# A change to a kernel

A Trainium2 kernel in raw Bass. Each change is traced through the code before it is run; then its result is given, and at the end why.

## The inputs

The reference program's inputs, by name, type and shape:

~~~text
x: float32 [32, 32, 512]
condB_coeff: float32 [32]
itok_B_0_15: int32 [32]
mask_Bx4096x4096_ik1: int32 [32, 512, 512]
L0_cond_W: float32 [512, 512]
L0_cond_b: float32 [512]
L1_cond_weights: float32 [16, 32, 32]
~~~

## The kernel

This version passes the check below.

~~~python
from contextlib import ExitStack
import concourse.bass as bass
from concourse import mybir
F32 = mybir.dt.float32
I32 = mybir.dt.int32
ALU = mybir.AluOpType
ACT = mybir.ActivationFunctionType
AX_X = mybir.AxisListType.X
P = 128
def cond_resid_kernel(
    nc: bass.Bass,
    x: bass.AP,
    coeff: bass.AP,
    cond: bass.AP,
    mask: bass.AP,
    W: bass.AP,
    bias: bass.AP,
    weights: bass.AP,
    out: bass.AP,
):
    B, S, D = x.shape
    NCOND, C, _ = weights.shape
    T = D // P
    BG = P // S
    G = B // BG
    SLOTS = 2 * BG
    MIX_FREE = 1
    LAST = G - 1
    HALF = D // 2
    GAP = P // NCOND
    assert S == C == 32 and T == BG == 4 and G % 2 == 0 and B * S == 2 * T * P and 2 * NCOND == C
    x_v = x.rearrange("b s d -> (b s) d").rearrange("(n p r) d -> n p (r d)", n=2, r=T)
    out_v = out.rearrange("(g b) s d -> g (b s) d", b=BG)
    mask_v = mask.rearrange("b (p t) o -> b p (t o)", p=P)
    w_v = W.rearrange("(p q) i -> p q i", q=T)
    cw_v = weights.rearrange("n c d -> n (c d)")
    with ExitStack() as ctx:
        def sb(name, shape, dt=F32):
            return ctx.enter_context(nc.sbuf_tensor(name, shape, dt))
        def pb(name, shape):
            return ctx.enter_context(nc.psum_tensor(name, shape, F32))
        def sem(name):
            return ctx.enter_context(nc.semaphore(name))
        raw = sb("raw", [P, SLOTS, T * D], I32)
        sgn = sb("sgn", [P, BG, T * D])
        x_in = sb("x_in", [P, 2, T * D])
        xT = sb("xT", [P, T, B * S])
        x1 = sb("x1", [P, BG, D])
        y = sb("y", [P, G, D])
        w_in = y[:, 0:T, :]
        cw = y[:, T:T + C * C // D, :].rearrange("n a e -> n (a e)")
        wT = sb("wT", [P, T * D])
        w2 = sb("w2", [P, B, C])
        w2r = sb("w2r", [P, G, BG * C])
        x_now = sb("x_now", [P, BG, T * S])
        w2_now = sb("w2_now", [P, BG * C])
        ident = sb("ident", [P, P])
        ident_c = sb("ident_c", [P, C])
        kq = sb("kq", [P, 1])
        ones = sb("ones", [C, P])
        row = sb("row", [1, 2 * B])
        cond_row = sb("cond_row", [1, B], I32)
        wrap = sb("wrap", [1, 2 * B])
        bias_row = sb("bias_row", [1, D])
        bias_all = sb("bias_all", [P, D])
        twice_c = sb("twice_c", [P, B])
        minus_c = sb("minus_c", [P, B])
        onehot = sb("onehot", [P, T, B])
        acc = [pb(f"acc{n}", [P, D]) for n in range(BG)]
        mix = pb("mix", [P, D])
        spare = pb("spare", [P, D])
        gat = [pb(f"gat{n}", [P, D]) for n in range(2)]
        xtr = [[spare, acc[0], acc[1], acc[2]], [acc[3], spare, acc[0], acc[1]]]
        half_landed = [sem(f"half_landed{n}") for n in range(2)]
        mask_landed = [sem(f"mask_landed{n}") for n in range(SLOTS)]
        w_landed = sem("w_landed")
        x_landed = [sem(f"x_landed{n}") for n in range(2)]
        small_landed = sem("small_landed")
        cw_zero = sem("cw_zero")
        cw_landed = sem("cw_landed")
        ident_zero = sem("ident_zero")
        ident_ready = sem("ident_ready")
        kq_ready = sem("kq_ready")
        ones_ready = sem("ones_ready")
        table_step = sem("table_step")
        row_ready = sem("row_ready")
        bc_done = sem("bc_done")
        bias_done = sem("bias_done")
        bias_ready = sem("bias_ready")
        coeff_ready = sem("coeff_ready")
        onehot_ready = sem("onehot_ready")
        gather_done = sem("gather_done")
        w2_turned = sem("w2_turned")
        w2_ready = sem("w2_ready")
        staged = sem("staged")
        staged_w2 = sem("staged_w2")
        wT_done = sem("wT_done")
        wT_act = sem("wT_act")
        wT_dve = sem("wT_dve")
        xtr_done = sem("xtr_done")
        xT_act = sem("xT_act")
        xT_dve = sem("xT_dve")
        signs = sem("signs")
        acc_done = sem("acc_done")
        x1_ready = sem("x1_ready")
        mix_done = sem("mix_done")
        y_ready = sem("y_ready")
        stored = sem("stored")
        last_stored = sem("last_stored")
        block = ctx.enter_context(nc.Block())
        @block.sync
        def _(sp):
            def load_mask(b):
                if b >= SLOTS:
                    sp.wait_ge(signs, 2 * (b - SLOTS) + 2)
                sp.dma_start(raw[:, b % SLOTS, :], mask_v[b, :, :]).then_inc(mask_landed[b % SLOTS], 16)
            def store(g):
                sp.wait_ge(y_ready, MIX_FREE + g + 1)
                sp.dma_start(out_v[g, :, :], y[:, g, :]).then_inc(stored, 16)
            sp.dma_start(w_in, w_v).then_inc(w_landed, 16)
            sp.dma_start(x_in[:, 0, :], x_v[0, :, :]).then_inc(x_landed[0], 16)
            sp.dma_start(x_in[:, 1, :], x_v[1, :, :]).then_inc(x_landed[1], 16)
            for b in range(B - 1):
                load_mask(b)
            sp.wait_ge(signs, 2 * (B - 1 - SLOTS) + 2)
            for n in range(2):
                lo = 2 * D * n
                sp.dma_start(raw[:, SLOTS - 1, lo:lo + 2 * D], mask_v[B - 1, :, lo:lo + 2 * D])\
                    .then_inc(half_landed[n], 16)
            for g in range(LAST):
                store(g)
            sp.wait_ge(y_ready, MIX_FREE + LAST + 1)
            sp.dma_start(out_v[LAST, 0:P - S, :], y[0:P - S, LAST, :]).then_inc(last_stored, 16)
            sp.wait_ge(y_ready, MIX_FREE + LAST + 2)
            sp.dma_start(out_v[LAST, P - S:P, 0:HALF], y[P - S:P, LAST, 0:HALF]).then_inc(last_stored, 16)
            sp.wait_ge(last_stored, 48)
            sp.wait_ge(stored, 16 * LAST)
        @block.gpsimd
        def _(pool):
            nc.gpsimd.memset(ident[:, :], 0.0).then_inc(ident_zero, 1)
            pool.wait_ge(ident_zero, 1)
            nc.gpsimd.affine_select(out=ident[:, :], in_=ident[:, :], compare_op=ALU.not_equal, fill=1.0,
                                    base=0, pattern=[[-1, P]], channel_multiplier=1).then_inc(ident_ready, 1)
            nc.gpsimd.iota(kq[:, :], [[0, 1]], base=0, channel_multiplier=1,
                           allow_small_or_imprecise_dtypes=True).then_inc(kq_ready, 1)
            pool.wait_ge(table_step, 1)
            pool.wait_ge(w2_turned, 2)
            nc.gpsimd.tensor_tensor(
                w2r[:, :, :].rearrange("p g (b d) -> p g b d", b=BG),
                w2[:, :, :].rearrange("p (g b) d -> p g b d", b=BG),
                ident_c[:, :].unsqueeze(1).unsqueeze(1).to_broadcast([P, G, BG, C]),
                ALU.add).then_inc(w2_ready, 1)
        @block.scalar
        def _(act):
            act.dma_start(cond_row[:, :], cond.unsqueeze(0)).then_inc(small_landed, 16)
            act.dma_start(row[:, B:2 * B], coeff.unsqueeze(0)).then_inc(small_landed, 16)
            act.dma_start(bias_row[:, :], bias.unsqueeze(0)).then_inc(small_landed, 16)
            act.wait_ge(cw_zero, 1)
            act.dma_start(cw[0:P:GAP, :], cw_v).then_inc(cw_landed, 16)
            for t in range(0, T, 2):
                act.wait_ge(wT_done, t + 1)
                nc.scalar.activation(wT[:, D * t:D * t + D], acc[t][:, :], ACT.Copy).then_inc(wT_act, 1)
            def copy_x(n, t):
                act.wait_ge(xtr_done, T * n + t + 1)
                nc.scalar.activation(xT[:, t, D * n:D * n + D], xtr[n][t][:, :], ACT.Copy).then_inc(xT_act, 1)
            for n in range(2):
                copy_x(n, 0)
                copy_x(n, 2)
            act.wait_ge(bias_done, 1)
            nc.scalar.activation(bias_all[:, :], mix[:, :], ACT.Copy).then_inc(bias_ready, 1)
            def stage(b):
                nc.scalar.activation(x_now[:, b % BG, :].rearrange("p (t s) -> p t s", t=T),
                                     xT[:, :, S * b:S * b + S], ACT.Copy).then_inc(staged, 1)
            def evacuate(b):
                g, j = b // BG, b % BG
                act.wait_ge(acc_done, b + 1)
                if j == 0 and g > 0:
                    act.wait_ge(mix_done, g)
                nc.scalar.activation(x1[:, j, :], acc[j][:, :], ACT.Copy).then_inc(x1_ready, 1)
            act.wait_ge(xT_act, 4)
            act.wait_ge(xT_dve, 4)
            for b in range(BG):
                stage(b)
            for b in range(B - 1):
                evacuate(b)
                if b + BG < B:
                    stage(b + BG)
                if b % BG == 0:
                    act.wait_ge(w2_ready, 1)
                    nc.scalar.activation(w2_now[:, :], w2r[:, b // BG, :], ACT.Copy).then_inc(staged_w2, 1)
            act.wait_ge(acc_done, B)
            for lo in (0, HALF):
                nc.scalar.activation(x1[:, BG - 1, lo:lo + HALF], acc[3][:, lo:lo + HALF], ACT.Copy)\
                    .then_inc(x1_ready, 1)
            act.wait_ge(y_ready, MIX_FREE + LAST + 3)
            act.dma_start(out_v[LAST, P - S:P, HALF:D], y[P - S:P, LAST, HALF:D]).then_inc(last_stored, 16)
        @block.vector
        def _(dve):
            nc.vector.nop().then_inc(y_ready, MIX_FREE)
            nc.vector.memset(ones[:, :], 1.0).then_inc(ones_ready, 1)
            nc.vector.memset(cw, 0.0).then_inc(cw_zero, 1)
            dve.wait_ge(ident_ready, 1)
            nc.vector.tensor_reduce(ident_c[:, :], ident[:, :].rearrange("p (k c) -> p c k", c=C),
                                    AX_X, ALU.add).then_inc(table_step, 1)
            dve.wait_ge(small_landed, 48)
            nc.vector.tensor_scalar(wrap[:, 0:B], cond_row[:, :], 0.0, float(NCOND), ALU.is_lt, ALU.mult)\
                .then_inc(table_step, 1)
            dve.wait_ge(table_step, 2)
            nc.vector.tensor_tensor(wrap[:, B:2 * B], cond_row[:, :], wrap[:, 0:B], ALU.add)\
                .then_inc(table_step, 1)
            dve.wait_ge(table_step, 3)
            nc.vector.tensor_scalar(row[:, 0:B], wrap[:, B:2 * B], 0.0, float(NCOND - 1), ALU.max, ALU.min)\
                .then_inc(row_ready, 1)
            def copy_w(t):
                dve.wait_ge(wT_done, t + 1)
                nc.vector.tensor_copy(wT[:, D * t:D * t + D], acc[t][:, :]).then_inc(wT_dve, 1)
            copy_w(1)
            dve.wait_ge(bc_done, 1)
            dve.wait_ge(kq_ready, 1)
            nc.vector.tensor_scalar(onehot[:, :, :], mix[:, 0:B].unsqueeze(1).to_broadcast([P, T, B]),
                                    float(GAP), kq[:, 0:1], ALU.mult, ALU.is_equal).then_inc(onehot_ready, 1)
            nc.vector.tensor_scalar(twice_c[:, :], mix[:, B:2 * B], 2.0, None, ALU.mult).then_inc(coeff_ready, 1)
            nc.vector.tensor_scalar(minus_c[:, :], mix[:, B:2 * B], -1.0, None, ALU.mult).then_inc(coeff_ready, 1)
            copy_w(3)
            def copy_x(n, t):
                dve.wait_ge(xtr_done, T * n + t + 1)
                nc.vector.tensor_copy(xT[:, t, D * n:D * n + D], xtr[n][t][:, :]).then_inc(xT_dve, 1)
            def convert(b):
                dve.wait_ge(mask_landed[b % SLOTS], 16 * (b // SLOTS) + 16)
                if b >= BG:
                    dve.wait_ge(acc_done, b - BG + 1)
                nc.vector.tensor_scalar(sgn[:, b % BG, :], raw[:, b % SLOTS, :], twice_c[:, b:b + 1],
                                        minus_c[:, b:b + 1], ALU.mult, ALU.add).then_inc(signs, 2)
            def convert_half(n):
                lo = 2 * D * n
                dve.wait_ge(half_landed[n], 16)
                dve.wait_ge(acc_done, B - BG)
                nc.vector.tensor_scalar(sgn[:, BG - 1, lo:lo + 2 * D], raw[:, SLOTS - 1, lo:lo + 2 * D],
                                        twice_c[:, B - 1:B], minus_c[:, B - 1:B], ALU.mult, ALU.add)\
                    .then_inc(signs, 1)
            def turn_weights(n):
                dve.wait_ge(gather_done, 1)
                nc.vector.transpose(
                    w2[:, :, n * NCOND:n * NCOND + NCOND].rearrange("p b d -> p d b"),
                    gat[n][:, :].rearrange("p (d c) -> p d c", c=C)).then_inc(w2_turned, 1)
            def finish(g, bank, p0, p1, lo, hi):
                nc.vector.scalar_tensor_tensor(y[p0:p1, g, lo:hi], bias_all[p0:p1, lo:hi],
                                               gat[0][p0:p1, 0:1], bank, ALU.mult, ALU.add).then_inc(y_ready, 1)
            copy_x(0, 1)
            copy_x(0, 3)
            turn_weights(0)
            turn_weights(1)
            copy_x(1, 1)
            copy_x(1, 3)
            dve.wait_ge(coeff_ready, 2)
            for b in range(BG + 1):
                convert(b)
            dve.wait_ge(bias_ready, 1)
            for g in range(LAST):
                convert(BG * g + BG + 1)
                dve.wait_ge(mix_done, g + 1)
                finish(g, mix[:, :], 0, P, 0, D)
                convert(BG * g + BG + 2)
                if g < LAST - 1:
                    convert(BG * g + BG + 3)
                    convert(BG * g + BG + 4)
            convert_half(0)
            convert_half(1)
            dve.wait_ge(mix_done, G)
            finish(LAST, mix[0:P - S, :], 0, P - S, 0, D)
            dve.wait_ge(mix_done, G + 1)
            finish(LAST, acc[0][P - S:P, 0:HALF], P - S, P, 0, HALF)
            dve.wait_ge(mix_done, G + 2)
            finish(LAST, acc[1][P - S:P, 0:HALF], P - S, P, HALF, D)
        @block.tensor
        def _(pe):
            def linear(g, j):
                pe.wait_ge(staged, BG * g + j + 1)
                for t in range(T):
                    nc.tensor.matmul(acc[j][S * t:S * t + S, :], x_now[:, j, S * t:S * t + S],
                                     wT[:, D * t:D * t + D], start=True, stop=False)
            def signed(g, j, half):
                pe.wait_ge(signs, 2 * BG * g + 2 * j + 1 + half)
                for t in range(2 * half, 2 * half + 2):
                    last = nc.tensor.matmul(acc[j][S * t:S * t + S, :], x_now[:, j, S * t:S * t + S],
                                            sgn[:, j, D * t:D * t + D], start=False, stop=True)
                return last
            def sample(g, j):
                linear(g, j)
                signed(g, j, 0)
                signed(g, j, 1).then_inc(acc_done, 1)
            def second(bank, j, lo, w):
                return nc.tensor.matmul(bank[S * j:S * j + S, 0:w], w2_now[:, C * j:C * j + C],
                                        x1[:, j, lo:lo + w], start=True, stop=True)
            def column_sums():
                nc.tensor.matmul(gat[0][:, 0:1], w2_now[0:C, :], ones[0:C, 0:1], start=True, stop=True)
            def transpose_w(t):
                for q in range(T):
                    to = acc[t][:, :].rearrange("p (a q) -> p q a", q=T)[:, q, :]
                    block_w = w_in[:, q, :].rearrange("p (a t) -> p t a", t=T)[:, t, :]
                    if q == t:
                        nc.tensor.matmul(to, block_w, ident[:, :], start=True, stop=False)
                        last = nc.tensor.matmul(to, ident[:, :], ident[:, :], start=False, stop=True)
                    else:
                        last = nc.tensor.transpose(to, block_w, ident[:, :])
                last.then_inc(wT_done, 1)
            def transpose_x(n, t):
                for r in range(T):
                    last = nc.tensor.transpose(xtr[n][t][:, :].rearrange("p (i r) -> p r i", r=T)[:, r, :],
                                               x_in[:, n, D * r:D * r + D].rearrange("p (a t) -> p t a", t=T)[:, t, :],
                                               ident[:, :])
                last.then_inc(xtr_done, 1)
            pe.wait_ge(ident_ready, 1)
            pe.wait_ge(w_landed, 16)
            transpose_w(0)
            transpose_w(1)
            pe.wait_ge(ones_ready, 1)
            pe.wait_ge(row_ready, 1)
            nc.tensor.matmul(mix[:, 0:2 * B], ones[0:1, :], row[:, :], start=True, stop=True).then_inc(bc_done, 1)
            transpose_w(2)
            transpose_w(3)
            pe.wait_ge(x_landed[0], 16)
            transpose_x(0, 0)
            pe.wait_ge(wT_act, 1)
            transpose_x(0, 1)
            pe.wait_ge(wT_dve, 1)
            transpose_x(0, 2)
            pe.wait_ge(wT_act, 2)
            transpose_x(0, 3)
            pe.wait_ge(onehot_ready, 1)
            pe.wait_ge(cw_landed, 16)
            for n in range(2):
                last = nc.tensor.matmul(
                    gat[n][:, :], onehot[:, :, :].rearrange("n t b -> n (t b)"),
                    cw.rearrange("n (c d) -> n d c", c=C)[:, n * NCOND:n * NCOND + NCOND, :],
                    start=True, stop=True)
            last.then_inc(gather_done, 1)
            pe.wait_ge(x_landed[1], 16)
            pe.wait_ge(wT_dve, 2)
            transpose_x(1, 0)
            pe.wait_ge(xT_act, 1)
            transpose_x(1, 1)
            pe.wait_ge(xT_dve, 1)
            transpose_x(1, 2)
            pe.wait_ge(xT_act, 2)
            transpose_x(1, 3)
            pe.wait_ge(coeff_ready, 2)
            nc.tensor.matmul(mix[:, :], ones[0:1, :], bias_row[:, :], start=True, stop=True).then_inc(bias_done, 1)
            for j in range(BG - 1):
                sample(0, j)
            pe.wait_ge(w2_turned, 2)
            with pe.Fori(0, LAST) as g:
                sample(g, BG - 1)
                sample(g + 1, 0)
                pe.wait_ge(staged_w2, g + 1)
                pe.wait_ge(x1_ready, BG * g + BG)
                pe.wait_ge(y_ready, MIX_FREE + g)
                column_sums()
                for j in range(BG):
                    last = second(mix, j, 0, D)
                last.then_inc(mix_done, 1)
                for j in range(1, BG - 1):
                    sample(g + 1, j)
            linear(LAST, BG - 1)
            pe.wait_ge(staged_w2, G)
            pe.wait_ge(y_ready, MIX_FREE + LAST)
            column_sums()
            pe.wait_ge(x1_ready, B - 2)
            for j in range(BG - 2):
                second(mix, j, 0, D)
            signed(LAST, BG - 1, 0)
            pe.wait_ge(x1_ready, B - 1)
            second(mix, BG - 2, 0, D).then_inc(mix_done, 1)
            signed(LAST, BG - 1, 1).then_inc(acc_done, 1)
            for n, (bank, lo) in enumerate([(acc[0], 0), (acc[1], HALF)]):
                pe.wait_ge(x1_ready, B + n)
                second(bank, BG - 1, lo, HALF).then_inc(mix_done, 1)
_INS = ["x", "condB_coeff", "itok_B_0_15", "mask_Bx4096x4096_ik1", "L0_cond_W", "L0_cond_b", "L1_cond_weights"]
def kernel(**inputs):
    import numpy as _np
    import concourse.bacc as _bacc
    from concourse import mybir as _mybir
    from concourse.bass_utils import run_bass_kernel_spmd as _run
    nc = _bacc.Bacc("TRN2", target_bir_lowering=False, num_devices=1)
    arrays, args = {}, []
    for name in _INS:
        a = _np.ascontiguousarray(inputs[name])
        arrays[f"in_{name}_dram"] = a
        args.append(nc.dram_tensor(f"in_{name}_dram", a.shape, _mybir.dt.from_np(a.dtype), kind="ExternalInput").ap())
    out = nc.dram_tensor("out_dram", inputs["x"].shape, _mybir.dt.float32, kind="ExternalOutput").ap()
    cond_resid_kernel(nc, *args, out)
    r = _run(nc, [arrays], core_ids=[0])
    return r.results[0]["out_dram"]
~~~

## The check

Each version is built for the chip and then run in the instruction-level simulator with its race detector on. The run must end, and the outputs must be finite and agree with the reference within bounds. A version can fail by a data race, a semaphore race, a deadlock, NaN or inf, wrong values, a read of memory that it has not written, or a refusal by the build. The simulator fills memory that was never written with NaN and refuses most reads of bytes that still belong to an earlier tile.

## Change 1, to the kernel above

~~~diff
--- before.py
+++ after.py
@@ -24,9 +24,7 @@
     BG = P // S
     G = B // BG
     SLOTS = 2 * BG
-    MIX_FREE = 1
     LAST = G - 1
-    HALF = D // 2
     GAP = P // NCOND
     assert S == C == 32 and T == BG == 4 and G % 2 == 0 and B * S == 2 * T * P and 2 * NCOND == C
     x_v = x.rearrange("b s d -> (b s) d").rearrange("(n p r) d -> n p (r d)", n=2, r=T)
@@ -42,20 +40,19 @@
         def sem(name):
             return ctx.enter_context(nc.semaphore(name))
         raw = sb("raw", [P, SLOTS, T * D], I32)
-        sgn = sb("sgn", [P, BG, T * D])
-        x_in = sb("x_in", [P, 2, T * D])
+        sgn = sb("sgn", [P, SLOTS, T * D])
+        x_in = sgn[:, SLOTS - 2:SLOTS, :]
+        ones_w = sgn[:, 0, :]
         xT = sb("xT", [P, T, B * S])
-        x1 = sb("x1", [P, BG, D])
+        x1 = sb("x1", [P, SLOTS, D])
+        w_in = x1[:, 0:T, :]
+        cw = x1[:, T:T + C * C // D, :].rearrange("n a e -> n (a e)")
         y = sb("y", [P, G, D])
-        w_in = y[:, 0:T, :]
-        cw = y[:, T:T + C * C // D, :].rearrange("n a e -> n (a e)")
-        wT = sb("wT", [P, T * D])
+        wT = sb("wT", [P, T, D])
         w2 = sb("w2", [P, B, C])
-        w2r = sb("w2r", [P, G, BG * C])
-        x_now = sb("x_now", [P, BG, T * S])
-        w2_now = sb("w2_now", [P, BG * C])
+        x_now = sb("x_now", [P, 2, T, P])
+        w2_now = sb("w2_now", [P, 2, BG * C])
         ident = sb("ident", [P, P])
-        ident_c = sb("ident_c", [P, C])
         kq = sb("kq", [P, 1])
         ones = sb("ones", [C, P])
         row = sb("row", [1, 2 * B])
@@ -66,20 +63,21 @@
         twice_c = sb("twice_c", [P, B])
         minus_c = sb("minus_c", [P, B])
         onehot = sb("onehot", [P, T, B])
-        acc = [pb(f"acc{n}", [P, D]) for n in range(BG)]
-        mix = pb("mix", [P, D])
-        spare = pb("spare", [P, D])
-        gat = [pb(f"gat{n}", [P, D]) for n in range(2)]
-        xtr = [[spare, acc[0], acc[1], acc[2]], [acc[3], spare, acc[0], acc[1]]]
+        acc = pb("acc", [P, BG, D])
+        mix = pb("mix", [P, 2, D])
+        gat = pb("gat", [P, 2, D])
+        mask_landed = [sem(f"mask_landed{n}") for n in range(SLOTS)]
         half_landed = [sem(f"half_landed{n}") for n in range(2)]
-        mask_landed = [sem(f"mask_landed{n}") for n in range(SLOTS)]
         w_landed = sem("w_landed")
         x_landed = [sem(f"x_landed{n}") for n in range(2)]
         small_landed = sem("small_landed")
         cw_zero = sem("cw_zero")
         cw_landed = sem("cw_landed")
+        cw_ready = sem("cw_ready")
         ident_zero = sem("ident_zero")
         ident_ready = sem("ident_ready")
+        ones_w_zero = sem("ones_w_zero")
+        ones_w_ready = sem("ones_w_ready")
         kq_ready = sem("kq_ready")
         ones_ready = sem("ones_ready")
         table_step = sem("table_step")
@@ -91,15 +89,12 @@
         onehot_ready = sem("onehot_ready")
         gather_done = sem("gather_done")
         w2_turned = sem("w2_turned")
-        w2_ready = sem("w2_ready")
-        staged = sem("staged")
-        staged_w2 = sem("staged_w2")
         wT_done = sem("wT_done")
-        wT_act = sem("wT_act")
-        wT_dve = sem("wT_dve")
+        wT_ready = sem("wT_ready")
         xtr_done = sem("xtr_done")
         xT_act = sem("xT_act")
         xT_dve = sem("xT_dve")
+        staged = sem("staged")
         signs = sem("signs")
         acc_done = sem("acc_done")
         x1_ready = sem("x1_ready")
@@ -110,30 +105,26 @@
         block = ctx.enter_context(nc.Block())
         @block.sync
         def _(sp):
-            def load_mask(b):
+            sp.dma_start(w_in, w_v).then_inc(w_landed, 16)
+            for n in range(2):
+                sp.dma_start(x_in[:, n, :], x_v[n, :, :]).then_inc(x_landed[n], 16)
+            for b in range(B - 1):
                 if b >= SLOTS:
-                    sp.wait_ge(signs, 2 * (b - SLOTS) + 2)
+                    sp.wait_ge(acc_done, b - SLOTS + 1)
                 sp.dma_start(raw[:, b % SLOTS, :], mask_v[b, :, :]).then_inc(mask_landed[b % SLOTS], 16)
-            def store(g):
-                sp.wait_ge(y_ready, MIX_FREE + g + 1)
-                sp.dma_start(out_v[g, :, :], y[:, g, :]).then_inc(stored, 16)
-            sp.dma_start(w_in, w_v).then_inc(w_landed, 16)
-            sp.dma_start(x_in[:, 0, :], x_v[0, :, :]).then_inc(x_landed[0], 16)
-            sp.dma_start(x_in[:, 1, :], x_v[1, :, :]).then_inc(x_landed[1], 16)
-            for b in range(B - 1):
-                load_mask(b)
-            sp.wait_ge(signs, 2 * (B - 1 - SLOTS) + 2)
+            sp.wait_ge(acc_done, B - SLOTS)
             for n in range(2):
                 lo = 2 * D * n
                 sp.dma_start(raw[:, SLOTS - 1, lo:lo + 2 * D], mask_v[B - 1, :, lo:lo + 2 * D])\
                     .then_inc(half_landed[n], 16)
             for g in range(LAST):
-                store(g)
-            sp.wait_ge(y_ready, MIX_FREE + LAST + 1)
+                sp.wait_ge(y_ready, g + 1)
+                sp.dma_start(out_v[g, :, :], y[:, g, :]).then_inc(stored, 16)
+            sp.wait_ge(y_ready, G)
             sp.dma_start(out_v[LAST, 0:P - S, :], y[0:P - S, LAST, :]).then_inc(last_stored, 16)
-            sp.wait_ge(y_ready, MIX_FREE + LAST + 2)
-            sp.dma_start(out_v[LAST, P - S:P, 0:HALF], y[P - S:P, LAST, 0:HALF]).then_inc(last_stored, 16)
-            sp.wait_ge(last_stored, 48)
+            sp.wait_ge(y_ready, G + 1)
+            sp.dma_start(out_v[LAST, P - S:P, :], y[P - S:P, LAST, :]).then_inc(last_stored, 16)
+            sp.wait_ge(last_stored, 32)
             sp.wait_ge(stored, 16 * LAST)
         @block.gpsimd
         def _(pool):
@@ -141,15 +132,32 @@
             pool.wait_ge(ident_zero, 1)
             nc.gpsimd.affine_select(out=ident[:, :], in_=ident[:, :], compare_op=ALU.not_equal, fill=1.0,
                                     base=0, pattern=[[-1, P]], channel_multiplier=1).then_inc(ident_ready, 1)
+            nc.gpsimd.memset(ones_w, 0.0).then_inc(ones_w_zero, 1)
+            pool.wait_ge(ones_w_zero, 1)
+            ones_tp = ones_w.rearrange("p (t o) -> p t o", t=T)
+            nc.gpsimd.affine_select(out=ones_tp, in_=ones_tp, compare_op=ALU.not_equal, fill=1.0,
+                                    base=0, pattern=[[1, T], [-1, D]], channel_multiplier=T)\
+                .then_inc(ones_w_ready, 1)
             nc.gpsimd.iota(kq[:, :], [[0, 1]], base=0, channel_multiplier=1,
                            allow_small_or_imprecise_dtypes=True).then_inc(kq_ready, 1)
-            pool.wait_ge(table_step, 1)
-            pool.wait_ge(w2_turned, 2)
-            nc.gpsimd.tensor_tensor(
-                w2r[:, :, :].rearrange("p g (b d) -> p g b d", b=BG),
-                w2[:, :, :].rearrange("p (g b) d -> p g b d", b=BG),
-                ident_c[:, :].unsqueeze(1).unsqueeze(1).to_broadcast([P, G, BG, C]),
-                ALU.add).then_inc(w2_ready, 1)
+            pool.wait_ge(cw_landed, 16)
+            nc.gpsimd.tensor_scalar(cw[:, 0:C * C:C + 1], cw[:, 0:C * C:C + 1], 1.0, None, ALU.add)\
+                .then_inc(cw_ready, 1)
+            for g in range(G):
+                if g == 0:
+                    pool.wait_ge(xT_act, 2)
+                elif g == G // 2:
+                    pool.wait_ge(xT_act, 3)
+                    pool.wait_ge(xT_dve, 1)
+                if g >= 2:
+                    pool.wait_ge(mix_done, 2 * g - 2)
+                nc.gpsimd.tensor_copy(x_now[:, g % 2, :, :], xT[:, :, P * g:P * g + P]).then_inc(staged, BG // 2)
+                if g == 0:
+                    pool.wait_ge(w2_turned, 2)
+                if g >= 2:
+                    pool.wait_ge(y_ready, g - 1)
+                nc.gpsimd.tensor_copy(w2_now[:, g % 2, :].rearrange("p (b d) -> p b d", b=BG),
+                                      w2[:, BG * g:BG * g + BG, :]).then_inc(staged, BG // 2)
         @block.scalar
         def _(act):
             act.dma_start(cond_row[:, :], cond.unsqueeze(0)).then_inc(small_landed, 16)
@@ -157,224 +165,160 @@
             act.dma_start(bias_row[:, :], bias.unsqueeze(0)).then_inc(small_landed, 16)
             act.wait_ge(cw_zero, 1)
             act.dma_start(cw[0:P:GAP, :], cw_v).then_inc(cw_landed, 16)
-            for t in range(0, T, 2):
-                act.wait_ge(wT_done, t + 1)
-                nc.scalar.activation(wT[:, D * t:D * t + D], acc[t][:, :], ACT.Copy).then_inc(wT_act, 1)
-            def copy_x(n, t):
-                act.wait_ge(xtr_done, T * n + t + 1)
-                nc.scalar.activation(xT[:, t, D * n:D * n + D], xtr[n][t][:, :], ACT.Copy).then_inc(xT_act, 1)
-            for n in range(2):
-                copy_x(n, 0)
-                copy_x(n, 2)
+            def copy_x(n, t, banks):
+                act.wait_ge(xtr_done, T * n + t + 2)
+                nc.scalar.activation(xT[:, t:t + 2, D * n:D * n + D], banks, ACT.Copy).then_inc(xT_act, 1)
+            copy_x(0, 0, mix[:, :, :])
+            copy_x(0, 2, gat[:, :, :])
+            copy_x(1, 0, acc[:, 0:2, :])
             act.wait_ge(bias_done, 1)
-            nc.scalar.activation(bias_all[:, :], mix[:, :], ACT.Copy).then_inc(bias_ready, 1)
-            def stage(b):
-                nc.scalar.activation(x_now[:, b % BG, :].rearrange("p (t s) -> p t s", t=T),
-                                     xT[:, :, S * b:S * b + S], ACT.Copy).then_inc(staged, 1)
+            nc.scalar.activation(bias_all[:, :], gat[:, 0, :], ACT.Copy).then_inc(bias_ready, 1)
             def evacuate(b):
-                g, j = b // BG, b % BG
                 act.wait_ge(acc_done, b + 1)
-                if j == 0 and g > 0:
-                    act.wait_ge(mix_done, g)
-                nc.scalar.activation(x1[:, j, :], acc[j][:, :], ACT.Copy).then_inc(x1_ready, 1)
-            act.wait_ge(xT_act, 4)
-            act.wait_ge(xT_dve, 4)
-            for b in range(BG):
-                stage(b)
-            for b in range(B - 1):
-                evacuate(b)
-                if b + BG < B:
-                    stage(b + BG)
-                if b % BG == 0:
-                    act.wait_ge(w2_ready, 1)
-                    nc.scalar.activation(w2_now[:, :], w2r[:, b // BG, :], ACT.Copy).then_inc(staged_w2, 1)
-            act.wait_ge(acc_done, B)
-            for lo in (0, HALF):
-                nc.scalar.activation(x1[:, BG - 1, lo:lo + HALF], acc[3][:, lo:lo + HALF], ACT.Copy)\
-                    .then_inc(x1_ready, 1)
-            act.wait_ge(y_ready, MIX_FREE + LAST + 3)
-            act.dma_start(out_v[LAST, P - S:P, HALF:D], y[P - S:P, LAST, HALF:D]).then_inc(last_stored, 16)
+                return nc.scalar.activation(x1[:, b % SLOTS, :], acc[:, b % BG, :], ACT.Copy)
+            def convert_slice(b, t):
+                lo = D * t
+                return nc.scalar.activation(sgn[:, b % SLOTS, lo:lo + D], raw[:, b % SLOTS, lo:lo + D], ACT.Identity,
+                                            bias=minus_c[:, b:b + 1], scale=twice_c[:, b:b + 1])
+            for b in range(B - 4):
+                evacuate(b).then_inc(x1_ready, 1)
+            evacuate(B - 4)
+            act.wait_ge(mask_landed[SLOTS - 2], 16 * (B // SLOTS))
+            convert_slice(B - 2, T - 1).then_inc(x1_ready, 1)
+            evacuate(B - 3)
+            act.wait_ge(half_landed[0], 16)
+            convert_slice(B - 1, 1).then_inc(x1_ready, 1)
+            evacuate(B - 2).then_inc(x1_ready, 1)
+            evacuate(B - 1).then_inc(x1_ready, 1)
         @block.vector
         def _(dve):
-            nc.vector.nop().then_inc(y_ready, MIX_FREE)
+            nc.vector.memset(cw, 0.0).then_inc(cw_zero, 1)
             nc.vector.memset(ones[:, :], 1.0).then_inc(ones_ready, 1)
-            nc.vector.memset(cw, 0.0).then_inc(cw_zero, 1)
-            dve.wait_ge(ident_ready, 1)
-            nc.vector.tensor_reduce(ident_c[:, :], ident[:, :].rearrange("p (k c) -> p c k", c=C),
-                                    AX_X, ALU.add).then_inc(table_step, 1)
             dve.wait_ge(small_landed, 48)
             nc.vector.tensor_scalar(wrap[:, 0:B], cond_row[:, :], 0.0, float(NCOND), ALU.is_lt, ALU.mult)\
                 .then_inc(table_step, 1)
-            dve.wait_ge(table_step, 2)
+            dve.wait_ge(table_step, 1)
             nc.vector.tensor_tensor(wrap[:, B:2 * B], cond_row[:, :], wrap[:, 0:B], ALU.add)\
                 .then_inc(table_step, 1)
-            dve.wait_ge(table_step, 3)
+            dve.wait_ge(table_step, 2)
             nc.vector.tensor_scalar(row[:, 0:B], wrap[:, B:2 * B], 0.0, float(NCOND - 1), ALU.max, ALU.min)\
                 .then_inc(row_ready, 1)
-            def copy_w(t):
-                dve.wait_ge(wT_done, t + 1)
-                nc.vector.tensor_copy(wT[:, D * t:D * t + D], acc[t][:, :]).then_inc(wT_dve, 1)
-            copy_w(1)
             dve.wait_ge(bc_done, 1)
             dve.wait_ge(kq_ready, 1)
-            nc.vector.tensor_scalar(onehot[:, :, :], mix[:, 0:B].unsqueeze(1).to_broadcast([P, T, B]),
+            nc.vector.tensor_scalar(onehot[:, :, :], gat[:, 1, 0:B].unsqueeze(1).to_broadcast([P, T, B]),
                                     float(GAP), kq[:, 0:1], ALU.mult, ALU.is_equal).then_inc(onehot_ready, 1)
-            nc.vector.tensor_scalar(twice_c[:, :], mix[:, B:2 * B], 2.0, None, ALU.mult).then_inc(coeff_ready, 1)
-            nc.vector.tensor_scalar(minus_c[:, :], mix[:, B:2 * B], -1.0, None, ALU.mult).then_inc(coeff_ready, 1)
-            copy_w(3)
-            def copy_x(n, t):
-                dve.wait_ge(xtr_done, T * n + t + 1)
-                nc.vector.tensor_copy(xT[:, t, D * n:D * n + D], xtr[n][t][:, :]).then_inc(xT_dve, 1)
-            def convert(b):
-                dve.wait_ge(mask_landed[b % SLOTS], 16 * (b // SLOTS) + 16)
-                if b >= BG:
-                    dve.wait_ge(acc_done, b - BG + 1)
-                nc.vector.tensor_scalar(sgn[:, b % BG, :], raw[:, b % SLOTS, :], twice_c[:, b:b + 1],
-                                        minus_c[:, b:b + 1], ALU.mult, ALU.add).then_inc(signs, 2)
-            def convert_half(n):
-                lo = 2 * D * n
-                dve.wait_ge(half_landed[n], 16)
-                dve.wait_ge(acc_done, B - BG)
-                nc.vector.tensor_scalar(sgn[:, BG - 1, lo:lo + 2 * D], raw[:, SLOTS - 1, lo:lo + 2 * D],
-                                        twice_c[:, B - 1:B], minus_c[:, B - 1:B], ALU.mult, ALU.add)\
-                    .then_inc(signs, 1)
-            def turn_weights(n):
+            nc.vector.tensor_scalar(twice_c[:, :], gat[:, 1, B:2 * B], 2.0, None, ALU.mult).then_inc(coeff_ready, 1)
+            nc.vector.tensor_scalar(minus_c[:, :], gat[:, 1, B:2 * B], -1.0, None, ALU.mult).then_inc(coeff_ready, 1)
+            dve.wait_ge(ones_w_ready, 1)
+            for t in range(0, T, 2):
+                dve.wait_ge(wT_done, t + 2)
+                nc.vector.tensor_tensor(wT[:, t:t + 2, :], acc[:, t:t + 2, :],
+                                        ones_w.rearrange("p (t o) -> p t o", t=T)[:, t:t + 2, :], ALU.add)\
+                    .then_inc(wT_ready, 1)
+            dve.wait_ge(xtr_done, 2 * T)
+            nc.vector.tensor_copy(xT[:, 2:T, D:2 * D], acc[:, 2:T, :]).then_inc(xT_dve, 1)
+            for n in range(2):
                 dve.wait_ge(gather_done, 1)
                 nc.vector.transpose(
                     w2[:, :, n * NCOND:n * NCOND + NCOND].rearrange("p b d -> p d b"),
-                    gat[n][:, :].rearrange("p (d c) -> p d c", c=C)).then_inc(w2_turned, 1)
-            def finish(g, bank, p0, p1, lo, hi):
-                nc.vector.scalar_tensor_tensor(y[p0:p1, g, lo:hi], bias_all[p0:p1, lo:hi],
-                                               gat[0][p0:p1, 0:1], bank, ALU.mult, ALU.add).then_inc(y_ready, 1)
-            copy_x(0, 1)
-            copy_x(0, 3)
-            turn_weights(0)
-            turn_weights(1)
-            copy_x(1, 1)
-            copy_x(1, 3)
+                    mix[:, n, :].rearrange("p (d c) -> p d c", c=C)).then_inc(w2_turned, 1)
+            def convert(b, t0, t1):
+                lo, hi = D * t0, D * t1
+                return nc.vector.tensor_scalar(sgn[:, b % SLOTS, lo:hi], raw[:, b % SLOTS, lo:hi],
+                                               twice_c[:, b:b + 1], minus_c[:, b:b + 1], ALU.mult, ALU.add)
+            def finish(g, p0, p1):
+                nc.vector.scalar_tensor_tensor(y[p0:p1, g, :], bias_all[p0:p1, :], gat[p0:p1, g % 2, 0:1],
+                                               mix[p0:p1, g % 2, :], ALU.mult, ALU.add).then_inc(y_ready, 1)
             dve.wait_ge(coeff_ready, 2)
-            for b in range(BG + 1):
-                convert(b)
-            dve.wait_ge(bias_ready, 1)
-            for g in range(LAST):
-                convert(BG * g + BG + 1)
-                dve.wait_ge(mix_done, g + 1)
-                finish(g, mix[:, :], 0, P, 0, D)
-                convert(BG * g + BG + 2)
-                if g < LAST - 1:
-                    convert(BG * g + BG + 3)
-                    convert(BG * g + BG + 4)
-            convert_half(0)
-            convert_half(1)
-            dve.wait_ge(mix_done, G)
-            finish(LAST, mix[0:P - S, :], 0, P - S, 0, D)
-            dve.wait_ge(mix_done, G + 1)
-            finish(LAST, acc[0][P - S:P, 0:HALF], P - S, P, 0, HALF)
-            dve.wait_ge(mix_done, G + 2)
-            finish(LAST, acc[1][P - S:P, 0:HALF], P - S, P, HALF, D)
+            dve.wait_ge(wT_ready, 2)
+            for b in range(B - 1):
+                dve.wait_ge(mask_landed[b % SLOTS], 16 * (b // SLOTS) + 16)
+                convert(b, 0, T if b < B - 2 else T - 1).then_inc(signs, 1)
+                if b == BG:
+                    dve.wait_ge(bias_ready, 1)
+                if b % BG == 0 and b > 0:
+                    dve.wait_ge(mix_done, 2 * (b // BG))
+                    finish(b // BG - 1, 0, P)
+            dve.wait_ge(half_landed[0], 16)
+            convert(B - 1, 0, 1)
+            dve.wait_ge(half_landed[1], 16)
+            convert(B - 1, 2, T).then_inc(signs, 1)
+            dve.wait_ge(mix_done, 2 * G - 1)
+            finish(LAST, 0, P - S)
+            dve.wait_ge(mix_done, 2 * G)
+            finish(LAST, P - S, P)
         @block.tensor
         def _(pe):
-            def linear(g, j):
-                pe.wait_ge(staged, BG * g + j + 1)
-                for t in range(T):
-                    nc.tensor.matmul(acc[j][S * t:S * t + S, :], x_now[:, j, S * t:S * t + S],
-                                     wT[:, D * t:D * t + D], start=True, stop=False)
-            def signed(g, j, half):
-                pe.wait_ge(signs, 2 * BG * g + 2 * j + 1 + half)
-                for t in range(2 * half, 2 * half + 2):
-                    last = nc.tensor.matmul(acc[j][S * t:S * t + S, :], x_now[:, j, S * t:S * t + S],
-                                            sgn[:, j, D * t:D * t + D], start=False, stop=True)
-                return last
-            def sample(g, j):
-                linear(g, j)
-                signed(g, j, 0)
-                signed(g, j, 1).then_inc(acc_done, 1)
-            def second(bank, j, lo, w):
-                return nc.tensor.matmul(bank[S * j:S * j + S, 0:w], w2_now[:, C * j:C * j + C],
-                                        x1[:, j, lo:lo + w], start=True, stop=True)
-            def column_sums():
-                nc.tensor.matmul(gat[0][:, 0:1], w2_now[0:C, :], ones[0:C, 0:1], start=True, stop=True)
-            def transpose_w(t):
+            pe.wait_ge(ident_ready, 1)
+            pe.wait_ge(w_landed, 16)
+            for t in range(T):
                 for q in range(T):
-                    to = acc[t][:, :].rearrange("p (a q) -> p q a", q=T)[:, q, :]
-                    block_w = w_in[:, q, :].rearrange("p (a t) -> p t a", t=T)[:, t, :]
-                    if q == t:
-                        nc.tensor.matmul(to, block_w, ident[:, :], start=True, stop=False)
-                        last = nc.tensor.matmul(to, ident[:, :], ident[:, :], start=False, stop=True)
-                    else:
-                        last = nc.tensor.transpose(to, block_w, ident[:, :])
+                    last = nc.tensor.transpose(acc[:, t, :].rearrange("p (a q) -> p q a", q=T)[:, q, :],
+                                               w_in[:, q, :].rearrange("p (a t) -> p t a", t=T)[:, t, :],
+                                               ident[:, :])
                 last.then_inc(wT_done, 1)
-            def transpose_x(n, t):
+            pe.wait_ge(ones_ready, 1)
+            pe.wait_ge(row_ready, 1)
+            nc.tensor.matmul(gat[:, 1, 0:2 * B], ones[0:1, :], row[:, :], start=True, stop=True).then_inc(bc_done, 1)
+            def transpose_x(n, t, bank):
                 for r in range(T):
-                    last = nc.tensor.transpose(xtr[n][t][:, :].rearrange("p (i r) -> p r i", r=T)[:, r, :],
+                    last = nc.tensor.transpose(bank.rearrange("p (i r) -> p r i", r=T)[:, r, :],
                                                x_in[:, n, D * r:D * r + D].rearrange("p (a t) -> p t a", t=T)[:, t, :],
                                                ident[:, :])
                 last.then_inc(xtr_done, 1)
-            pe.wait_ge(ident_ready, 1)
-            pe.wait_ge(w_landed, 16)
-            transpose_w(0)
-            transpose_w(1)
-            pe.wait_ge(ones_ready, 1)
-            pe.wait_ge(row_ready, 1)
-            nc.tensor.matmul(mix[:, 0:2 * B], ones[0:1, :], row[:, :], start=True, stop=True).then_inc(bc_done, 1)
-            transpose_w(2)
-            transpose_w(3)
             pe.wait_ge(x_landed[0], 16)
-            transpose_x(0, 0)
-            pe.wait_ge(wT_act, 1)
-            transpose_x(0, 1)
-            pe.wait_ge(wT_dve, 1)
-            transpose_x(0, 2)
-            pe.wait_ge(wT_act, 2)
-            transpose_x(0, 3)
+            transpose_x(0, 0, mix[:, 0, :])
+            transpose_x(0, 1, mix[:, 1, :])
+            transpose_x(0, 2, gat[:, 0, :])
             pe.wait_ge(onehot_ready, 1)
-            pe.wait_ge(cw_landed, 16)
+            pe.wait_ge(coeff_ready, 2)
+            transpose_x(0, 3, gat[:, 1, :])
+            pe.wait_ge(x_landed[1], 16)
+            pe.wait_ge(wT_ready, 2)
+            for t in range(T):
+                transpose_x(1, t, acc[:, t, :])
+            pe.wait_ge(xT_act, 2)
+            nc.tensor.matmul(gat[:, 0, :], ones[0:1, :], bias_row[:, :], start=True, stop=True).then_inc(bias_done, 1)
+            pe.wait_ge(cw_ready, 1)
             for n in range(2):
                 last = nc.tensor.matmul(
-                    gat[n][:, :], onehot[:, :, :].rearrange("n t b -> n (t b)"),
+                    mix[:, n, :], onehot[:, :, :].rearrange("n t b -> n (t b)"),
                     cw.rearrange("n (c d) -> n d c", c=C)[:, n * NCOND:n * NCOND + NCOND, :],
                     start=True, stop=True)
             last.then_inc(gather_done, 1)
-            pe.wait_ge(x_landed[1], 16)
-            pe.wait_ge(wT_dve, 2)
-            transpose_x(1, 0)
-            pe.wait_ge(xT_act, 1)
-            transpose_x(1, 1)
+            def linear(g, j):
+                for t in range(T):
+                    nc.tensor.matmul(acc[S * t:S * t + S, j, :], x_now[:, g, t, S * j:S * j + S], wT[:, t, :],
+                                     start=True, stop=False)
+            def signed(g, j):
+                for t in range(T):
+                    last = nc.tensor.matmul(acc[S * t:S * t + S, j, :], x_now[:, g, t, S * j:S * j + S],
+                                            sgn[:, BG * g + j, D * t:D * t + D], start=False, stop=True)
+                last.then_inc(acc_done, 1)
+            def second(g, j):
+                return nc.tensor.matmul(mix[S * j:S * j + S, g, :], w2_now[:, g, C * j:C * j + C],
+                                        x1[:, BG * g + j, :], start=True, stop=True)
+            pe.wait_ge(xT_act, 3)
             pe.wait_ge(xT_dve, 1)
-            transpose_x(1, 2)
-            pe.wait_ge(xT_act, 2)
-            transpose_x(1, 3)
-            pe.wait_ge(coeff_ready, 2)
-            nc.tensor.matmul(mix[:, :], ones[0:1, :], bias_row[:, :], start=True, stop=True).then_inc(bias_done, 1)
-            for j in range(BG - 1):
-                sample(0, j)
-            pe.wait_ge(w2_turned, 2)
-            with pe.Fori(0, LAST) as g:
-                sample(g, BG - 1)
-                sample(g + 1, 0)
-                pe.wait_ge(staged_w2, g + 1)
-                pe.wait_ge(x1_ready, BG * g + BG)
-                pe.wait_ge(y_ready, MIX_FREE + g)
-                column_sums()
-                for j in range(BG):
-                    last = second(mix, j, 0, D)
-                last.then_inc(mix_done, 1)
-                for j in range(1, BG - 1):
-                    sample(g + 1, j)
-            linear(LAST, BG - 1)
-            pe.wait_ge(staged_w2, G)
-            pe.wait_ge(y_ready, MIX_FREE + LAST)
-            column_sums()
-            pe.wait_ge(x1_ready, B - 2)
-            for j in range(BG - 2):
-                second(mix, j, 0, D)
-            signed(LAST, BG - 1, 0)
-            pe.wait_ge(x1_ready, B - 1)
-            second(mix, BG - 2, 0, D).then_inc(mix_done, 1)
-            signed(LAST, BG - 1, 1).then_inc(acc_done, 1)
-            for n, (bank, lo) in enumerate([(acc[0], 0), (acc[1], HALF)]):
-                pe.wait_ge(x1_ready, B + n)
-                second(bank, BG - 1, lo, HALF).then_inc(mix_done, 1)
+            pe.wait_ge(bias_ready, 1)
+            with nc.Fori(0, B, SLOTS, engines=bass.OrderedEngineSet([pe.engine]), hint_back_edge=True) as turn:
+                for g in range(2):
+                    first = BG * g
+                    pe.wait_ge(staged, turn + (first + BG // 2))
+                    for j in range(BG):
+                        linear(g, j)
+                        if j >= 2:
+                            pe.wait_ge(x1_ready, turn + (first + j - 1))
+                        pe.wait_ge(signs, turn + (first + j + 1))
+                        signed(g, j)
+                    pe.wait_ge(staged, turn + (first + BG))
+                    nc.tensor.matmul(gat[:, g, 0:1], w2_now[0:C, g, :], ones[0:C, 0:1], start=True, stop=True)
+                    pe.wait_ge(x1_ready, turn + (first + BG - 1))
+                    for j in range(BG - 1):
+                        last = second(g, j)
+                    last.then_inc(mix_done, 1)
+                    pe.wait_ge(x1_ready, turn + (first + BG))
+                    second(g, BG - 1).then_inc(mix_done, 1)
 _INS = ["x", "condB_coeff", "itok_B_0_15", "mask_Bx4096x4096_ik1", "L0_cond_W", "L0_cond_b", "L1_cond_weights"]
 def kernel(**inputs):
     import numpy as _np
~~~

### Trace

1. The hunks, in order, with B=32, S=C=32, D=512, T=BG=4, G=8, SLOTS=8, LAST=7, NCOND=16.
- Constants: `MIX_FREE` and `HALF` go.
- SBUF: `sgn` grows to 8 slots. `x_in` becomes sgn slots 6-7 and `ones_w` sgn slot 0. `x1` grows to 8 slots, with `w_in` in slots 0-3 and `cw` in slots 4-5. `x_now` and `w2_now` get two slots; `w2r` and `ident_c` go.
- PSUM: `acc` has 4 banks, `mix` 2, `gat` 2.
- Semaphores: `cw_ready`, `ones_w_*` and `wT_ready` are new; `w2_ready`, `staged_w2`, `wT_act` and `wT_dve` go.
- SP: mask reload waits on `acc_done`; the tail has two stores.
- Pool: builds `ones_w`, adds the diagonal to `cw`, stages `x_now` and `w2_now`.
- ACT: two-bank copies, evacuation, two converted slices.
- DVE: wT add, one xT copy, transposes, converts, finishes.
- PE: new setup order, and a `Fori` of two groups per trip.

2. Space. In KiB: raw 64, sgn 64, xT 16, x1 16, y 16, wT 8, w2 4, x_now 4, w2_now 1, bias rows 4, the small tables about 3. That is about 200 of some 208. PSUM is 4+2+2 = 8 banks. Both fit.

3. Identity arithmetic. wT[p,t,o] holds W[o,4p+t], so the identity belongs where 4p+t-o=0. `pattern=[[1, T], [-1, D]], channel_multiplier=T` gives exactly 4p+t-o. For the second layer, `cw[:, 0:C * C:C + 1]` is c*32+d with c=d, 32 elements. It also puts ones in partitions that hold no condition, but onehot is 0 there and `cw` was memset, so each product is 0. After the 32x32 transpose, w2[32t+c,b,d] carries the added 1 at c=d, as `ident_c` did.

4. Aliases: who still reads each region when it is overwritten?
- `ones_w` is read by the wT add; `convert(0)` follows `dve.wait_ge(wT_ready, 2)`.
- `x_in` in sgn 6-7 is read by transposes; DVE passed `xtr_done` 8 before any convert.
- `w_in` is overwritten by `evacuate(0)`, after acc_done 1, behind all transposes on PE.
- `cw` in slots 4-5 is overwritten by `evacuate(4)`, after acc_done 5, behind the gather. Its writers are chained: memset, `cw_zero`, DMA, `cw_landed`, Pool add, `cw_ready`, gather.

5. Setup banks.
- W transposes fill acc 0-3, and the DVE add reads pairs at wT_done 2 and 4.
- The coefficient broadcast goes to gat 1. `transpose_x(0, 3, gat[:, 1, :])` comes after onehot_ready 1 and coeff_ready 2, so its three readers are finished.
- Half 1 of x goes to acc after wT_ready 2.
- ACT copies mix at xtr_done 2, gat at 4 and acc 0-1 at 6; DVE copies acc 2-3 at 8.
- Bias enters gat 0 and the gather enters mix after xT_act 2.
- Do those waits form a cycle? ACT reaches `bias_done` after three copies that need only transposes. PE's `cw_ready` needs Pool, whose earlier work depends on nothing of PE. No cycle.
- A single instruction may read several PSUM banks on this chip, as the Trainium skill's "Advanced Engine Details and Errata" states. The wT add has one PSUM tensor input.

6. Pool staging. Each group adds 2 for `x_now` and 2 for `w2_now`. Group 0 gives 2 and 4; group 3 gives 14 and 16; group 7 gives 30 and 32. PE waits 4G+2 and 4G+4: at turn=24, g=1 that is 30 and 32. xT columns 0..511 need xT_act 2, and group 4 also waits xT_act 3 and xT_dve 1. Overwriting slot g%2 waits mix_done 2g-2, which is the last `second` of group g-2.

7. Is mix or gat bank g%2 rewritten while `finish(g-2)` reads it? PE names no `y_ready`. Pool waits `y_ready, g - 1` before the `w2_now` copy, and PE's column sum and `second` follow staged 4g+4. For group 2: y_ready 1, then staged 12, then the PE write. Ordered through Pool. For groups 0 and 1, the readers of mix are the transposes (w2_turned 2 before the first w2 copy), the reader of gat 0 is the bias copy (`bias_ready`), and the reader of gat 1 is the second ACT copy.

8. acc and x1. `linear` of group G follows x1_ready 4G, the closing wait of the previous group, so all four banks are evacuated; group 0 has xT_act 3 and xT_dve 1. `evacuate(8)` overwrites x1 slot 0, read by `second` of group 0. Its acc_done 9 comes from a PE matmul behind those, and PE completes matmuls in program order.

9. raw and sgn. Mask 8 waits acc_done 1: signed(0) is complete and itself waited signs 1, so both raw 0 and sgn 0 are free. `convert(8)` waits mask_landed[0] at 32 and inherits that. Mask 30 waits acc_done 23, and the halves of 31 wait 24.

10. Tail counts. Evacuations 0..27 make x1_ready 28. `evacuate(28)` carries no increment; slice 3 of sample 30 makes 29. `evacuate(29)` is also silent, and slice 1 of sample 31 makes 30. The last two make 31 and 32. PE at turn=24, g=1 waits 29 before signed(30), 30 before signed(31), then 31 and 32 for `second`. DVE converts slices 0-2 of sample 30 (signs 31), then 0 and 2-3 of sample 31 (signs 32), so every slice is written. ACT waits mask_landed[6] at 64, the value of sample 30's load, and half_landed[0] covers slices 0-1. `twice_c` and `minus_c` are ordered by acc_done, behind signs, behind DVE.

11. Does the silence of the two evacuations and of `convert(B - 1, 0, 1)` lose an order? The next increment on the same engine comes from a later instruction. The Trainium skill's "PSUM — Partial Sum Buffer" calls the ScalarE and VectorE queues strict FIFO, and the DVE drains between operations. The reader is another engine behind that later increment, not the dangerous same-engine read.

12. Cycles in the tail. Evacuate 28 needs acc_done 29 and evacuate 29 needs 30; neither signed(28) nor signed(29) waits for a slice. DVE at b=4 waits mix_done 2, needing signs 4 and x1_ready 4, while signs is 5. At b=28 it needs mix_done 14, with signs already 29. SP stores follow all loads, and only SP's last two waits wait for them. y_ready ends at 9 = G+1; last_stored reaches 32 and stored 112.

13. Last bank sharing. `finish(LAST, 0, P - S)` starts at mix_done 15 and reads mix bank 1 on partitions 0-95, while PE may write partitions 96-127 of that bank in `second(1, 3)`. Is this a collision? The skill's PSUM page measures different quadrants of one bank as clean, and the split is exactly at 96. `start=True` clears bits only in the written quadrant. gat column 0 is not written then. It closes under the quadrant rule, though a coarser detector would object.

14. Operand legality. ACT reads int32 `raw` with per-partition scale and bias. The Trainium skill does not say that ACT refuses int32 SBUF input; this and the `nc.Fori` arguments are small residual risks. Pool touches only SBUF.

15. Weighing. No certain fault was found. The riskiest new access is the mix bank 1 read beside the last `second`, closed by the cut at partition 96 in `finish(LAST, 0, P - S)`. Next is the mix reuse, closed by `pool.wait_ge(y_ready, g - 1)`. The forecast is a pass, with a bank-level conflict report as the main alternative.

Verdict before the run: it passes the check (chance of passing: 82 in 100).

### Result

The version passed the check.

## Why change 1 passed

A near version failed with a semaphore race:

~~~text
SemaphoreRace: DVE (I-363) increments semaphore 138:signs from 124 to 125 and is not ordered after PE (I-528)'s wait for it >= 124, which can be met by Activation (I-247) (incremented it to 121) and also by this update: on hardware the wait may pass after either.
~~~

From that version to this one (the hunks that bear on the fault; 3 others are left out):

~~~diff
--- before.py
+++ after.py
@@ -176,23 +176,23 @@
             def evacuate(b):
                 act.wait_ge(acc_done, b + 1)
-                nc.scalar.activation(x1[:, b % SLOTS, :], acc[:, b % BG, :], ACT.Copy).then_inc(x1_ready, T)
+                return nc.scalar.activation(x1[:, b % SLOTS, :], acc[:, b % BG, :], ACT.Copy)
             def convert_slice(b, t):
                 lo = D * t
-                nc.scalar.activation(sgn[:, b % SLOTS, lo:lo + D], raw[:, b % SLOTS, lo:lo + D], ACT.Identity,
-                                     bias=minus_c[:, b:b + 1], scale=twice_c[:, b:b + 1]).then_inc(signs, 1)
-            for b in range(B - 3):
-                evacuate(b)
+                return nc.scalar.activation(sgn[:, b % SLOTS, lo:lo + D], raw[:, b % SLOTS, lo:lo + D], ACT.Identity,
+                                            bias=minus_c[:, b:b + 1], scale=twice_c[:, b:b + 1])
+            for b in range(B - 4):
+                evacuate(b).then_inc(x1_ready, 1)
+            evacuate(B - 4)
             act.wait_ge(mask_landed[SLOTS - 2], 16 * (B // SLOTS))
-            convert_slice(B - 2, T - 1)
+            convert_slice(B - 2, T - 1).then_inc(x1_ready, 1)
             evacuate(B - 3)
             act.wait_ge(half_landed[0], 16)
-            convert_slice(B - 1, 1)
-            evacuate(B - 2)
-            evacuate(B - 1)
+            convert_slice(B - 1, 1).then_inc(x1_ready, 1)
+            evacuate(B - 2).then_inc(x1_ready, 1)
+            evacuate(B - 1).then_inc(x1_ready, 1)
         @block.vector
         def _(dve):
             nc.vector.memset(cw, 0.0).then_inc(cw_zero, 1)
             nc.vector.memset(ones[:, :], 1.0).then_inc(ones_ready, 1)
-            dve.nop().then_inc(y_ready, STEP)
             dve.wait_ge(small_landed, 48)
             nc.vector.tensor_scalar(wrap[:, 0:B], cond_row[:, :], 0.0, float(NCOND), ALU.is_lt, ALU.mult)\
@@ -225,14 +225,14 @@
             def convert(b, t0, t1):
                 lo, hi = D * t0, D * t1
-                nc.vector.tensor_scalar(sgn[:, b % SLOTS, lo:hi], raw[:, b % SLOTS, lo:hi], twice_c[:, b:b + 1],
-                                        minus_c[:, b:b + 1], ALU.mult, ALU.add).then_inc(signs, t1 - t0)
+                return nc.vector.tensor_scalar(sgn[:, b % SLOTS, lo:hi], raw[:, b % SLOTS, lo:hi],
+                                               twice_c[:, b:b + 1], minus_c[:, b:b + 1], ALU.mult, ALU.add)
             def finish(g, p0, p1):
                 nc.vector.scalar_tensor_tensor(y[p0:p1, g, :], bias_all[p0:p1, :], gat[p0:p1, g % 2, 0:1],
-                                               mix[p0:p1, g % 2, :], ALU.mult, ALU.add).then_inc(y_ready, GROUP)
+                                               mix[p0:p1, g % 2, :], ALU.mult, ALU.add).then_inc(y_ready, 1)
             dve.wait_ge(coeff_ready, 2)
             dve.wait_ge(wT_ready, 2)
             for b in range(B - 1):
                 dve.wait_ge(mask_landed[b % SLOTS], 16 * (b // SLOTS) + 16)
-                convert(b, 0, T if b < B - 2 else T - 1)
+                convert(b, 0, T if b < B - 2 else T - 1).then_inc(signs, 1)
                 if b == BG:
                     dve.wait_ge(bias_ready, 1)
@@ -243,5 +243,5 @@
             convert(B - 1, 0, 1)
             dve.wait_ge(half_landed[1], 16)
-            convert(B - 1, 2, T)
+            convert(B - 1, 2, T).then_inc(signs, 1)
             dve.wait_ge(mix_done, 2 * G - 1)
             finish(LAST, 0, P - S)
@@ -302,21 +302,21 @@
             pe.wait_ge(xT_dve, 1)
             pe.wait_ge(bias_ready, 1)
-            with nc.Fori(0, STEP * (G // 2), STEP, engines=bass.OrderedEngineSet([pe.engine]),
-                         hint_back_edge=True) as turn:
+            with nc.Fori(0, B, SLOTS, engines=bass.OrderedEngineSet([pe.engine]), hint_back_edge=True) as turn:
                 for g in range(2):
-                    at = GROUP * g
-                    pe.wait_ge(staged, turn + (at + GROUP // 2))
+                    first = BG * g
+                    pe.wait_ge(staged, turn + (first + BG // 2))
                     for j in range(BG):
                         linear(g, j)
-                        pe.wait_ge(signs, turn + (at + T * j + T))
+                        if j >= 2:
+                            pe.wait_ge(x1_ready, turn + (first + j - 1))
+                        pe.wait_ge(signs, turn + (first + j + 1))
                         signed(g, j)
-                    pe.wait_ge(staged, turn + (at + GROUP))
-                    pe.wait_ge(y_ready, turn + (at + GROUP))
+                    pe.wait_ge(staged, turn + (first + BG))
                     nc.tensor.matmul(gat[:, g, 0:1], w2_now[0:C, g, :], ones[0:C, 0:1], start=True, stop=True)
-                    pe.wait_ge(x1_ready, turn + (at + T * (BG - 1)))
+                    pe.wait_ge(x1_ready, turn + (first + BG - 1))
                     for j in range(BG - 1):
                         last = second(g, j)
                     last.then_inc(mix_done, 1)
-                    pe.wait_ge(x1_ready, turn + (at + GROUP))
+                    pe.wait_ge(x1_ready, turn + (first + BG))
                     second(g, BG - 1).then_inc(mix_done, 1)
 _INS = ["x", "condB_coeff", "itok_B_0_15", "mask_Bx4096x4096_ik1", "L0_cond_W", "L0_cond_b", "L1_cond_weights"]
~~~

The tail could break most easily, where ACT and DVE share the conversion of samples 30 and 31.

In the near version both engines incremented `signs`. DVE gave 120 for samples 0 to 29 and 3 for sample 30, ACT gave 1 for slice 3, and PE waited for 124 before `signed(1, 2)` of the last trip. DVE then went on to `convert(B - 1, 0, 1)` without waiting for PE. Its increment could therefore stand in for ACT's: 120 + 3 + 1 = 124, with slice 3 of sample 30 still unwritten. The message names this: DVE goes from 124 to 125, unordered with PE's wait for 124. In the simulated order ACT had already made 121.

Here only DVE increments `signs`. ACT's slices ride on `x1_ready`, which only ACT increments, and `if j >= 2:` makes PE wait for 24 + 4 + 2 - 1 = 29 and then 30. `evacuate(B - 4)` and `evacuate(B - 3)` carry no increment, so 29 can only come from `convert_slice(B - 2, T - 1)` and 30 only from `convert_slice(B - 1, 1)`.

The deciding rule comes from the message: where a wait counts one engine's increment, no other engine's increment that is not ordered after that wait may be able to stand in for it.

The trace in hindsight. The forecast was right. Step 10 decided it, with 28, 29, 30, 31 and 32 on `x1_ready` and 31 and 32 on `signs`. It never says that each of the two semaphores has a single incrementing engine, which is what keeps the counts unambiguous. Step 11 is an inference: FIFO order is stated, but the skill's VectorE page says the DRAIN is no visibility fence and that an instruction not held starts earlier. The pass settles, for the checker only, the silent writes, step 13's split at partition 96, and step 14's int32 input and `nc.Fori` arguments. Chip behaviour: not run.

To carry over. When two engines each write part of what one wait guards, check whether either engine's next increment can replace the other's missing one. Separate semaphores, each incremented by one in-order engine, removed that ambiguity here.
